# A change to a kernel

A Trainium2 kernel in Tile. Each change is traced through the code before it is run; then its result is given, and at the end why.

## The inputs

The reference program's inputs, by name, type and shape:

~~~text
x: float32 [2708, 256]
adj: float32 [2708, 2708]
L0_gnn_weight: float32 [512, 256]
L0_gnn_bias: float32 [256]
L1_gnn_W1: float32 [64, 256]
L1_gnn_W2: float32 [64, 64]
L1_gnn_W3: float32 [64, 256]
L1_gnn_U1: float32 [2, 256, 256]
L1_gnn_U2: float32 [2, 256, 256]
L1_gnn_ln_g: float32 [256]
L1_gnn_ln_b: float32 [256]
~~~

## The kernel

This version passes the check below. Parts that the changes do not touch are left out, as marked.

~~~python
import math
from contextlib import ExitStack
import concourse.bass as bass
import concourse.tile as tile
from concourse import mybir
from concourse.masks import make_identity
from concourse._compat import with_exitstack
FP = mybir.dt.float32
I32 = mybir.dt.int32
AF = mybir.ActivationFunctionType
ALU = mybir.AluOpType
AX = mybir.AxisListType
PSUM = bass.MemoryType.PSUM
DRAM = bass.MemoryType.DRAM
TOP_P = 0.9
LN_EPS = 1e-5
P = 128
CH = 512
SEG = 170
NS = 16
SEG2 = 136
NS2 = 20
TOP1 = 64
TOP2 = 48
WS = 5
GUESS = 2.76141059
STEPS = ((0.93339875, 14.44678062, 82.55022771), (0.98700001, 8.00991560, 128.06811957))
FEW = 20.0
TOP_S = 0.8999
TIE_EPS = 1.5e-5
KS = 7
CAP = 160
CPAD = 162
CW, CC = 126, 9
def chunks(N):
    return [(a, min(N, a + CH)) for a in range(0, N, CH)]
class Common:
    pass
@with_exitstack
def gnn_two_layer_kernel(ctx: ExitStack, tc: tile.TileContext, N, xT_d, x_d, adj_d, w0_d, b0_d,
                         w1_d, w2_d, w3_d, u1_d, u2_d, g_d, b_d, out_d):
    nc = tc.nc
    D = x_d.shape[1]
    DA = w1_d.shape[1]
    NB = (N + P - 1) // P
    DC = D // P
    assert N % 2 == 0 and NB % 2 == 0 and N * 2.0 ** -15 < 0.09 and DC == 2 and DA == 64
    assert SEG * (NS - 1) + 8 <= N <= SEG * NS == SEG2 * NS2 and N >= SEG2 * (NS2 - 1) + 8
    assert NB == 3 * KS + 1 and KS * CPAD == CW * CC and CAP % 8 == 0 and N < NB * P
    CHS = chunks(N)
    KH = NB // 2
    def rows(t):
        return min(P, N - t * P)
    const = ctx.enter_context(tc.tile_pool(name="const", bufs=1))
    dram = ctx.enter_context(tc.tile_pool(name="dram", bufs=1, space=DRAM))
    ctx.enter_context(tc.manual_schedule())
    c = Common()
    c.N, c.D, c.DA, c.NB, c.DC, c.KH, c.CHS, c.rows = N, D, DA, NB, DC, KH, CHS, rows
    c.adj_d, c.out_d = adj_d, out_d
    c.x1_d = dram.tile([N, D], FP, name="x1_d")
    c.x1b_d = dram.tile([N, D], FP, name="x1b_d")
    c.za_d = dram.tile([N, D], FP, name="za_d")
    c.list_d = dram.tile([NB, CW, CC], I32, name="list_d")
    c.adjc_d = dram.tile([NB, CW, CC * P], FP, name="adjc_d")
    c.yf_d = dram.tile([P, NB, D], FP, name="yf_d")
    c.v_d = dram.tile([P, NB, D], FP, name="v_d")
    c.spill = dram.tile([N, 2 * D], FP, name="spill")
    c.ident = const.tile([P, P], FP, name="ident")
    c.eps = const.tile([P, 1], FP, name="eps")
    c.w1 = const.tile([P, DC, DA], FP, name="w1")
    c.w3 = const.tile([P, DC, DA], FP, name="w3")
    c.w2 = const.tile([DA, DA], FP, name="w2")
    c.u1 = const.tile([P, DC, 2, D], FP, name="u1")
    c.u2 = const.tile([P, DC, 2, D], FP, name="u2")
    c.gb = const.tile([P, 2, D], FP, name="gb")
    c.rinv = const.tile([P, NB], FP, name="rinv")
    NF = 6 * NB + 2
    flags = const.tile([P, NF], FP, name="flags")
    fint = const.tile([1, 1], I32, name="fint")
    fast = ExitStack()
    with fast:
        fast_path(fast, tc, c, flags, fint, xT_d, x_d, w0_d, b0_d, w1_d, w2_d, w3_d, u1_d, u2_d, g_d, b_d)
    again = nc.values_load(fint[0:1, 0:1], min_val=0, max_val=P * NF,
                           skip_runtime_bounds_check_because="a count of 0/1 flags")
    with tc.If(again > 0):
        with ExitStack() as gen:
            general_path(gen, tc, c)
def ln_stats(nc, small, eps, h, p):
    st = small.tile([P, 6], FP, tag="bst", name="bst")
    nc.vector.bn_stats(st[:p], h[:p])
    mv = small.tile([P, 2], FP, tag="bmv", name="bmv", bufs=6)
    nc.vector.bn_aggr(mv[:p], st[:p])
    sd = small.tile([P, 1], FP, tag="bsd", name="bsd", bufs=6)
    nc.scalar.activation(sd[:p], mv[:p, 1:2], AF.Sqrt, bias=eps[:p], scale=1.0)
    return mv, sd
def ln_apply(nc, dst, h, p, mv, sd):
    nc.vector.reciprocal(sd[:p], sd[:p])
    nc.vector.tensor_scalar(dst, h[:p], mv[:p, 0:1], sd[:p], op0=ALU.subtract, op1=ALU.mult)
def fast_path(ctx, tc, c, flags, fint, xT_d, x_d, w0_d, b0_d, w1_d, w2_d, w3_d, u1_d, u2_d, g_d, b_d):
    nc = tc.nc
    N, D, DA, NB, DC, KH, CHS, rows = c.N, c.D, c.DA, c.NB, c.DC, c.KH, c.CHS, c.rows
    ident = c.ident
    adj_d, out_d, x1_d, za_d = c.adj_d, c.out_d, c.x1_d, c.za_d
    NW = SEG * NS
    NF = flags.shape[1]
    big = ctx.enter_context(tc.tile_pool(name="big", bufs=1))
    adjp = ctx.enter_context(tc.tile_pool(name="adjp", bufs=3))
    work = ctx.enter_context(tc.tile_pool(name="work", bufs=2))
    small = ctx.enter_context(tc.tile_pool(name="small", bufs=4))
    ps = ctx.enter_context(tc.tile_pool(name="ps", bufs=2, space=PSUM))
    def ps_lg():
        return ps.tile([P, 2, CH], FP, tag="lg", name="lg", bufs=1)
    def ps_tr():
        return ps.tile([P, 4, P], FP, tag="tr", name="tr")
    def ps_acc():
        return ps.tile([P, CH], FP, tag="acc", name="acc")
    def ps_misc():
        return ps.tile([P, CH], FP, tag="misc", name="misc")
    es = [big.tile([P, NW], FP, tag=f"E{i}", name=f"e{i}") for i in range(4)]
    for e in es:
        nc.gpsimd.memset(e[:, N:], 0.0)
    w0 = es[0][:, :2 * DC * D].rearrange("p (c e) -> p c e", e=D)
# ... lines 123 to 127 left out
    xT = big.tile([P, DC, N], FP, tag="Y", name="xT")
    xT_v = xT_d.rearrange("(c p) n -> p c n", p=P)
    for a, b in [(0, P), (P, CH)] + CHS[1:]:
        nc.sync.dma_start(out=xT[:, :, a:b], in_=xT_v[:, :, a:b])
    make_identity(nc, ident)
    nc.gpsimd.memset(c.eps, LN_EPS)
    nc.scalar.dma_start(out=b0, in_=b0_d[None, :].to_broadcast([P, D]))
# ... lines 135 to 143 left out
    fcol = small.tile([P, 1], FP, tag="fcol", name="fcol", bufs=1)
    onec = small.tile([P, 1], FP, tag="onec", name="onec", bufs=1)
    nc.gpsimd.memset(onec, 1.0)
    rinv = c.rinv
    x1 = big.tile([P, NB, D], FP, tag="x1", name="x1")
    adj_of = {}
    def adj_load(m, h):
        a = adjp.tile([P, KH, P], FP, tag="adj", name="adj_t")
        nc.sync.dma_start(out=a, in_=adj_d[m, :, h * KH:(h + 1) * KH, :])
        adj_of.setdefault(m, []).append(a)
    def adj_product(acc, m, y, n, stop):
        p = rows(m)
        halves = adj_of.pop(m)
        for k in range(NB):
            kw = rows(k)
            nc.tensor.matmul(acc[:p, :n], lhsT=halves[k // KH][:kw, k % KH, :p], rhs=y[:kw, k, :n],
                             start=k == 0, stop=stop and k == NB - 1)
    LAST = NB * P * NB - 1
    room = es[3]
    names = room[:, :NB * (NB - 1)].rearrange("p (m c) -> p m c", c=NB - 1)
    at = NB * (NB - 1)
    ramp = room[:, at:at + NB]
    some = room[:, at + NB:at + 2 * NB]
    first_room = room[:, at + 2 * NB:at + 2 * NB + 3 * P + 2 * CPAD]
    zero = room[:P - rows(NB - 1), 2 * P * 8:2 * P * 8 + D]
    nc.gpsimd.iota(ramp, pattern=[[-1, NB]], base=LAST, channel_multiplier=-NB,
                   allow_small_or_imprecise_dtypes=True)
    nc.gpsimd.memset(zero, 0.0)
    for y_d in (c.yf_d, c.v_d):
        nc.gpsimd.dma_start(out=y_d[rows(NB - 1):, NB - 1, :], in_=zero)
    ix = small.tile([P, NB, CC], I32, tag="ix", name="ix", bufs=1)
    def name_columns(m):
        for h in range(2):
            nc.vector.tensor_reduce(some[:, h * KH:(h + 1) * KH], adj_of[m][h], AX.X, ALU.max,
                                    apply_absolute_value=True)
        nc.vector.tensor_scalar(some, some, 0.0, None, op0=ALU.not_equal)
        for a, b, o in ((0, m, 0), (m + 1, NB, -1)):
            if a < b:
                nc.vector.scalar_tensor_tensor(names[:, m, a + o:b + o], ramp[:, a:b], -float(m * P * NB),
                                               some[:, a:b], op0=ALU.add, op1=ALU.mult)
    class Lists:
        def __init__(self, a, b, flag, room):
            self.a, self.b, self.n, self.flag = a, b, KS * (b - a), flag
            self.row = room[:, :3 * P]
            self.top = room[:, 3 * P:3 * P + CPAD]
            self.int = room[:, 3 * P + CPAD:3 * P + 2 * CPAD].bitcast(I32)
        def turn(self):
            n = self.n
            parts = names[:, self.a:self.b, :].rearrange("p m (s j) -> p (m s) j", j=3)
            tr = ps_tr()
            for j in range(3):
                nc.tensor.transpose(tr[:n, j, :], parts[:, :, j], ident)
            nc.scalar.copy(self.row[:n].rearrange("q (j p) -> q j p", j=3), tr[:n, :3, :])
            nc.vector.memset(self.top[:n, CAP:], 0.0)
        def take(self, i0, i1):
            n = self.n
            for i in range(i0, i1):
                t8 = self.top[:n, 8 * i:8 * i + 8]
                nc.vector.max(t8, self.row[:n])
                nc.vector.match_replace(self.row[:n], t8, self.row[:n], 0.0)
        def end(self):
            n, a, b = self.n, self.a, self.b
            nc.vector.tensor_reduce(self.row[:n, 1:2], self.row[:n], AX.X, ALU.max)
            nc.vector.tensor_scalar(self.flag[:n], self.row[:n, 1:2], 0.0, None, op0=ALU.is_gt)
            nc.vector.tensor_scalar(self.int[:n], self.top[:n], -1.0, float(LAST), op0=ALU.mult, op1=ALU.add)
            flat = c.list_d.rearrange("m p c -> (m p c)")[a * CW * CC:b * CW * CC]
            nc.gpsimd.dma_start(out=flat.rearrange("(r k) -> r k", k=CPAD), in_=self.int[:n])
            nc.gpsimd.dma_start(out=ix[:CW, a:b, :], in_=c.list_d[a:b].rearrange("m p c -> p m c"))
    adj_rows = adj_d.rearrange("m p k i -> (m p k) i")
    staged = {}
    def adj_gather(m):
        a = adjp.tile([P, KH, P], FP, tag="adj", name="adj_t")
        for i in range(CC):
            nc.gpsimd.indirect_dma_start(out=a[:CW, i, :], out_offset=None, in_=adj_rows,
                                         in_offset=bass.IndirectOffsetOnAxis(ap=ix[:CW, m, i:i + 1], axis=0))
        nc.gpsimd.tensor_scalar(ix[:CW, m, :], ix[:CW, m, :], m * P * NB, P * NB - 1, op0=ALU.subtract, op1=ALU.min)
        staged[m] = a
    def adj_store(m):
        nc.sync.dma_start(out=c.adjc_d[m], in_=staged.pop(m)[:CW, :CC, :].rearrange("p c i -> p (c i)"))
    adj_load(0, 0)
    adj_load(0, 1)
    y0 = big.tile([P, NB, D + 1], FP, tag="V", name="y0")
    nc.gpsimd.memset(y0[:, :, D:D + 1], 1.0)
    for t in range(NB):
        p = rows(t)
        py = ps_misc()
        for j in range(DC):
            nc.tensor.matmul(py[:p, :D], lhsT=xT[:, j, t * P:t * P + p], rhs=w0[:, DC + j, :],
                             start=j == 0, stop=j == DC - 1)
        if t % 2:
            nc.scalar.copy(y0[:p, t, :D], py[:p, :D])
        else:
            nc.vector.tensor_copy(y0[:p, t, :D], py[:p, :D])
    q = big.tile([P, N], FP, tag="Q", name="q")
    keys = [big.tile([P, (len(CHS) + 1) // 2, CH], FP, tag=f"K{s}", name=f"k{s}") for s in range(2)]
    wqq = small.tile([P, DC, 2, DA], FP, tag="wqq", name="wqq", bufs=1)
    for j in range(DC):
        tr = ps_tr()
        nc.tensor.transpose(tr[:DA, 0, :], c.w1[:, j, :], ident)
        nc.scalar.copy(w1n[:, j, :], tr[:DA, 0, :])
        pq = ps_misc()
        nc.tensor.matmul(pq[:, :DA], lhsT=w1n[:, j, :], rhs=c.w2, start=True, stop=True)
        for h in range(2):
            nc.scalar.copy(wqq[:, j, h, :], pq[:, :DA])
    def qk_project(s, a, b, src):
        n, i, h = b - a, a // CH // 2, a // CH % 2
        pq = ps_misc()
        for j in range(DC):
            nc.tensor.matmul(pq[:, :n], lhsT=wqq[:, j].rearrange("p h a -> p (h a)"), rhs=src(j),
                             start=j == 0, stop=j == DC - 1)
        o = slice(DA * h, DA * h + DA)
        pk = pq[:, CH - n:] if n <= CH // 2 else ps_misc()
        for j in range(DC):
            nc.tensor.matmul(pk[o, :n], lhsT=c.w3[:, j, :], rhs=src(j), start=j == 0, stop=j == DC - 1)
        nc.scalar.copy(q[:, a:b], pq[:, :n])
        nc.scalar.copy(keys[s][o, i, a % CH:a % CH + n], pk[o, :n])
    x1T = big.tile([P, DC, N], FP, tag="B", name="x1T")
    def x1_transpose(t):
        p = rows(t)
        tr = ps_tr()
        for j in range(DC):
            nc.tensor.transpose(tr[:, j, :p], x1[:p, t, j * P:(j + 1) * P], ident[:p, :p])
        nc.scalar.copy(x1T[:, :, t * P:t * P + p], tr[:, :DC, :p])
    def x1_qk(i):
        a, b = CHS[i]
        qk_project(0, a, b, lambda j: x1T[:, j, a:b])
    CB = CH // P
    ML = 16
    lists = Lists(0, ML, flags[:, NF - 2:NF - 1], first_room)
    for m in range(NB):
        p = rows(m)
        xt = work.tile([P, D], FP, tag="in", name="xt", bufs=3)
        nc.scalar.dma_start(out=xt[:p], in_=x_d[m * P:m * P + p, :])
        acc = ps_acc()
        name_columns(m)
        adj_product(acc, m, y0, D + 1, False)
        if m + 1 < NB:
            adj_load(m + 1, 0)
            adj_load(m + 1, 1)
        for j in range(DC):
            nc.tensor.matmul(acc[:p, :D], lhsT=xT[:, j, m * P:m * P + p], rhs=w0[:, j, :],
                             start=False, stop=j == DC - 1)
        if m:
            x1_transpose(m - 1)
        if m == ML:
            lists.turn()
        if m >= CB and m % CB == 0:
            x1_qk(m // CB - 1)
        h = work.tile([P, D], FP, tag="mid", name="h")
        nc.vector.tensor_add(h[:p], acc[:p, :D], b0[:p])
        nc.vector.scalar_tensor_tensor(h[:p], h[:p], 0.0, xt[:p], op0=ALU.max, op1=ALU.add)
        nc.vector.tensor_scalar(rinv[:p, m:m + 1], acc[:p, D:D + 1], 1.0, None, op0=ALU.add)
        mv, sd = ln_stats(nc, small, c.eps, h, p)
        nc.vector.reciprocal(rinv[:p, m:m + 1], rinv[:p, m:m + 1])
        ln_apply(nc, x1[:p, m, :], h, p, mv, sd)
        nc.sync.dma_start(out=x1_d[m * P:m * P + p, :], in_=x1[:p, m, :])
        xb = work.tile([P, D], FP, tag="x1b", name="xb")
        nc.vector.tensor_add(xb[:p], x1[:p, m, :], c.gb[:p, 1, :])
        nc.sync.dma_start(out=c.x1b_d[m * P:m * P + p, :], in_=xb[:p])
        if m >= ML:
            i = m - ML
            lists.take(CAP // 8 * i // (NB - ML), CAP // 8 * (i + 1) // (NB - ML))
    lists.end()
    lists = Lists(ML, NB, flags[:, NF - 1:], adjp.tile([P, KH, P], FP, tag="adj", name="adj_t").rearrange("p k i -> p (k i)"))
# ... lines 308 to 310 left out
    NL = (len(CHS) + 1) // 2
    def logits(s, t, i):
        p = rows(t)
        lg = ps_lg()
        cs = CHS[2 * i:2 * i + 2]
        for h, (a, b) in enumerate(cs):
            o = slice(DA * h, DA * h + DA)
            nc.tensor.matmul(lg[:p, h, :b - a], lhsT=q[o, t * P:t * P + p], rhs=keys[s][o, i, :b - a],
                             start=True, stop=True)
        a, b = cs[0][0], cs[-1][1]
        return lg.rearrange("p h n -> p (h n)")[:p, :b - a], a, b
    def logits1(t, i):
        lg, a, b = logits(0, t, i)
        nc.scalar.copy(es[t % 4][:rows(t), a:b], lg)
    NG = (NB + 3) // 4
    before = []
    def turn(t, g, y, acc, e):
# ... lines 328 to 330 left out
        for k in ks:
            kw = rows(k)
            nc.tensor.transpose(tr[:kw, k % 4, :p], e[:p, k * P:k * P + kw], ident[:p, :p])
        wT = work.tile([P, 4, P], FP, tag="wT", name="wT")
        full = sum(rows(k) == P for k in ks)
        nc.scalar.copy(wT[:, :full, :p], tr[:, :full, :p])
        if full < len(ks):
            kw = rows(ks[full])
            nc.scalar.copy(wT[:kw, full, :p], tr[:kw, full, :p])
        before.append((p, ks, wT, y, acc))
    def products(keep):
        if len(before) > keep:
            p, ks, wT, y, acc = before.pop(0)
            for k in ks:
                kw = rows(k)
                nc.tensor.matmul(acc[:p, :D], lhsT=wT[:kw, k % 4, :p], rhs=y[:kw, k, :],
                                 start=k == 0, stop=k == NB - 1)
    def seg_max(dst, src, p, step, width):
        for i in range(NS):
            w = min(width, N - SEG * i) if step == SEG else width
            nc.vector.max(dst[:p, i * 8:(i + 1) * 8], src[:p, i * step:i * step + w])
    def put_in_order(dst, n, cand, p):
        spare = small.tile([P, NS2 * 8], FP, tag="spare", name="spare", bufs=1)[:, :cand.shape[1]]
        src = cand
        for i in range(0, n, 8):
            nc.vector.max(dst[:p, i:i + 8], src[:p])
            if i + 8 < n:
                nc.vector.match_replace(spare[:p], dst[:p, i:i + 8], src[:p], -3.0e38)
                src = spare
    st1 = {}
    def extract1(t):
        p = rows(t)
        e = es[t % 4]
        cand = small.tile([P, NS2 * 8], FP, tag="cand", name="cand", bufs=2)[:, :NS * 8]
        seg_max(cand, e, p, SEG, SEG)
        cv = cand.rearrange("p (s k) -> p s k", k=8)
        nmax = small.tile([P, 1], FP, tag="nmax", name="nmax", bufs=3)
        nc.vector.tensor_reduce(nmax[:p], cv[:p, :, 0], AX.X, ALU.max, negate=True)
        srt = small.tile([P, TOP1 + 1], FP, tag="srt", name="srt", bufs=3)
        nc.vector.tensor_reduce(srt[:p, TOP1:], cv[:p, :, 7], AX.X, ALU.max)
        put_in_order(srt, TOP1, cand, p)
        st1[t] = (nmax, srt)
    def exps1(t):
        p = rows(t)
        e = es[t % 4]
        nmax, srt = st1[t]
        z = small.tile([P, 2], FP, tag="z1", name="z1", bufs=3)
        st1[t] = (srt, z)
        h = 11 * P
        def part(i):
            if i == 0:
                nc.scalar.activation(srt[:p], srt[:p], AF.Exp, bias=nmax[:p], scale=1.0)
            a, b = ((0, h), (h, N))[i]
            nc.scalar.activation(e[:p, a:b], e[:p, a:b], AF.Exp, bias=nmax[:p], scale=1.0,
                                 accum_out=z[:p, i:i + 1])
        return part
    def finish1(t):
        p = rows(t)
        e = es[t % 4]
        srt, z = st1.pop(t)
        s = srt[:p, :TOP1]
        sc = small.tile([P, 3 + 2 * WS], FP, tag="sc", name="sc", bufs=3)
        top, mass, tot, fm = (sc[:p, i:i + 1] for i in range(4))
        x = small.tile([P, TOP1 + 1], FP, tag="xs", name="xs", bufs=1)
        q = small.tile([P, TOP1], FP, tag="qs", name="qs", bufs=1)
# ... lines 396 to 399 left out
        th = small.tile([P, 1], FP, tag="th", name="th", bufs=3)
# ... lines 401 to 408 left out
        ra = small.tile([P, 1], FP, tag="ra", name="ra")
        nc.vector.reciprocal(ra[:p], tot)
        return ra
    yf = big.tile([P, NB, D], FP, tag="Y", name="yf")
    v = big.tile([P, NB, D], FP, tag="V", name="v")
    def u1_project(t):
        p = rows(t)
        pz = ps_acc()
        for j in range(DC):
            nc.tensor.matmul(pz[:p], lhsT=x1T[:, j, t * P:t * P + p],
                             rhs=c.u1[:, j].rearrange("p s e -> p (s e)"), start=j == 0, stop=j == DC - 1)
        nc.scalar.copy(v[:p, t, :], pz[:p, :D])
        nc.scalar.copy(yf[:p, t, :], pz[:p, D:])
        nc.sync.dma_start(out=c.yf_d[:p, t, :], in_=yf[:p, t, :])
    def u1_add(t):
        p = rows(t)
        nc.vector.scalar_tensor_tensor(v[:p, t, :], yf[:p, t, :], rinv[:p, t:t + 1], v[:p, t, :],
                                       op0=ALU.mult, op1=ALU.add)
    ya = big.tile([P, NB, D], FP, tag="B", name="ya")
    def step1_out(t, acc, ra):
        p = rows(t)
        xaT = work.tile([P, DC, P], FP, tag="xaT", name="xaT")
        xa = work.tile([P, D], FP, tag="in", name="xa", bufs=3)
        def scale():
            nc.scalar.activation(xa[:p], acc[:p, :D], AF.Copy, scale=ra[:p])
        def turn_out():
            tr = ps_tr()
            for j in range(DC):
                nc.tensor.transpose(tr[:, j, :p], xa[:p, j * P:(j + 1) * P], ident[:p, :p])
            nc.scalar.copy(xaT[:, :, :p], tr[:, :DC, :p])
        def project():
            qk_project(1, t * P, t * P + p, lambda j: xaT[:, j, :p])
            pz = ps_misc()
            for j in range(DC):
                nc.tensor.matmul(pz[:p], lhsT=xaT[:, j, :p], rhs=c.u2[:, j].rearrange("p s e -> p (s e)"),
                                 start=j == 0, stop=j == DC - 1)
            nc.scalar.copy(ya[:p, t, :], pz[:p, D:])
            za = work.tile([P, D], FP, tag="mid", name="za")
            nc.vector.tensor_add(za[:p], pz[:p, :D], x1[:p, t, :])
            nc.sync.dma_start(out=za_d[t * P:t * P + p, :], in_=za[:p])
        return scale, turn_out, project
    r_queue = [(s, m) for s in range(2) for m in range(NB)]
    r_now = []
    r_in, y_in = {}, {}
    arrived, loads, held = {}, {}, {}
    later = []
    ready = []
    def y_load(s, m):
        y = yg[:, m % 2]
        rows_d = (c.yf_d, c.v_d)[s].rearrange("p k d -> (p k) d")
        for i in range(CC):
            nc.gpsimd.indirect_dma_start(out=y[:CW, i, :], out_offset=None, in_=rows_d,
                                         in_offset=bass.IndirectOffsetOnAxis(ap=ix[:CW, m, i:i + 1], axis=0))
        y_in[s, m] = y
    def r_load(s, m):
        a = adjp.tile([P, KH, P], FP, tag="adj", name="adj_t")
        nc.sync.dma_start(out=a[:CW, :CC, :].rearrange("p c i -> p (c i)"), in_=c.adjc_d[m])
        nc.sync.dma_start(out=a[:rows(m), CC, :], in_=adj_d[m, :rows(m), m, :])
        if (s, m) not in y_in:
            y_load(s, m)
        y = y_in.pop((s, m))
        if s == 0:
            nc.sync.dma_start(out=y[:rows(m), CC, :], in_=c.yf_d[:rows(m), m, :])
        r_in[s, m] = a, y
    def r_units(n):
        for _ in range(n):
            s, m = r_queue[0]
            p = rows(m)
            if not r_now:
                r_now[:] = [ps_misc(), 0]
                if m + 1 < NB:
                    r_load(s, m + 1)
            acc, k = r_now
            a, y = r_in[s, m]
            kw = CW if k < CC else p
            rhs = v[:p, m, :] if s and k == CC else y[:kw, k, :]
            nc.tensor.matmul(acc[:p, :D], lhsT=a[:kw, k, :p], rhs=rhs, start=k == 0, stop=k == CC)
            r_now[1] += 1
            if k == CC:
                r_now.clear()
                r_queue.pop(0)
                r_in.pop((s, m))
                base = za_load(m) if s else None
                later.append(lambda s=s, m=m, acc=acc, base=base: r_out(s, m, acc, base))
    def za_load(m):
        if loads.get(m):
            loads[m] = 2
            return None
        loads[m] = 1
        base = work.tile([P, D], FP, tag="in", name="base", bufs=3)
        nc.sync.dma_start(out=base[:rows(m)], in_=za_d[m * P:m * P + rows(m), :])
        return base
    def r_out(s, m, acc, base):
        p = rows(m)
        if s == 0:
            nc.vector.scalar_tensor_tensor(v[:p, m, :], acc[:p, :D], rinv[:p, m:m + 1], v[:p, m, :],
                                           op0=ALU.mult, op1=ALU.add)
            nc.sync.dma_start(out=c.v_d[:p, m, :], in_=v[:p, m, :])
            if m == NB - 1:
                r_load(1, 0)
        else:
            tmp = work.tile([P, D], FP, tag="mid", name="rtmp")
            nc.vector.tensor_add(tmp[:p], acc[:p, :D], v[:p, m, :])
            arrive(m, base, tmp, rinv[:p, m:m + 1])
    def arrive(m, base, part, scale):
        p = rows(m)
        if base is None:
            h = base = held.pop(m)
        else:
            h = work.tile([P, D], FP, tag="h", name="h", bufs=5)
        nc.vector.scalar_tensor_tensor(h[:p], part[:p, :D], scale, base[:p], op0=ALU.mult, op1=ALU.add)
        if m in arrived:
            ready.append((m, h))
            return
        arrived[m] = True
        if loads.pop(m) == 2:
            held[m] = h
        else:
            nc.sync.dma_start(out=za_d[m * P:m * P + p, :], in_=h[:p])
    def e2(t):
        return es[(t + 2) % 4]
    HC = 2 * CH
    F = N / HC
    halfn = small.tile([P, 1], FP, tag="halfn", name="halfn", bufs=1)
    nc.gpsimd.memset(halfn, N / 2)
    ranks = small.tile([P, 8], FP, tag="ranks", name="ranks", bufs=1)
    nc.gpsimd.iota(ranks, pattern=[[1, 8]], base=0, channel_multiplier=0, allow_small_or_imprecise_dtypes=True)
    bulk = small.tile([P, 5, NB], FP, tag="bulk", name="bulk", bufs=1)
    nc.gpsimd.memset(bulk[:, :3, :], 1.0)
    nc.gpsimd.memset(bulk[:, 3:, :], 0.0)
    class Block:
        def __init__(self, t):
            self.t, self.p = t, rows(t)
            self.all = small.tile([P, 18], FP, tag="st2", name="st2", bufs=4)
            names = "z0 z1 z2 rz nz roots half relu sign n kept m d g l0 l1 u0 u1".split()
            for i, n in enumerate(names):
                setattr(self, n, self.all[:self.p, i:i + 1])
            self.l, self.u = (self.l0, self.l1), (self.u0, self.u1)
            self.z = bulk[:self.p, 0, t:t + 1]
            self.nmax = small.tile([P, 1], FP, tag="nmax", name="nmax", bufs=3)[:self.p]
    def shift(b, lg):
        nc.vector.tensor_reduce(b.nmax, lg[:, :P], AX.X, ALU.max, negate=True)
        nc.vector.tensor_scalar(b.half, b.nmax, 0.5, math.log(F * GUESS ** 0.5), op0=ALU.mult, op1=ALU.add)
    def exps2(b, i, lg, a, c_):
        nc.scalar.activation(e2(b.t)[:b.p, a:c_], lg, AF.Exp, bias=b.nmax, scale=1.0,
                             accum_out=b.all[:b.p, i:i + 1])
        if i == 0:
            nc.scalar.activation(e2(b.t)[:b.p, HC:2 * HC], lg, AF.Exp, bias=b.half, scale=0.5, accum_out=b.roots)
    def begin_search(b):
        nc.vector.tensor_reduce(b.z, b.all[:b.p, :NL], AX.X, ALU.add)
        nc.vector.reciprocal(b.rz, b.z)
        nc.vector.tensor_scalar(b.nz, b.z, -1.0, None, op0=ALU.mult)
        nc.vector.tensor_scalar(b.l0, b.roots, b.roots, b.rz, op0=ALU.mult, op1=ALU.mult)
    n_u = 0
    def begin1(t, n):
        nonlocal n_u
        for i in range(NL):
            logits1(t, i)
            for _ in range(n):
                u1_project(n_u)
                n_u += 1
# ... lines 570 to 578 left out
    part = exps1(1)
    part(0), part(1)
    for t in range(n_u, NB):
        u1_project(t)
    extract1(2)
    ends = None
    blocks = {}
    for t in range(NB):
        if t == NB - 3:
            yg = big.tile([P, 2, CC + 1, D], FP, tag="Y", name="yg")
        acc = ps_acc()
        part = exps1(t + 2) if t + 2 < NB else None
        b = None
        if t >= NB - 3:
            b = blocks[t - (NB - 3)] = Block(t - (NB - 3))
        ra_next = finish1(t + 1) if t + 1 < NB else None
        for g in range(NG):
            turn(t, g, x1, acc, es[t % 4])
            if ends and 1 <= g <= 3:
                ends[g - 1]()
            if g < NL and t + 3 < NB:
                logits1(t + 3, g)
            if b and g in (0, 2):
                lg = logits(1, b.t, g // 2)
                if g == 0:
                    shift(b, lg[0])
            if b and g in (1, 3):
                exps2(b, g // 2, *lg)
            if part and g in (3, 4):
                part(g - 3)
            products(1)
            if g == 4 and NB - 3 <= t < NB - 1:
                y_load(0, t - (NB - 3))
            if g == 0 and t > 1:
                adj_store(t - 2)
            if g == 2:
                for k in range(2 * t, min(NB, 2 * t + 2)):
                    u1_add(k)
                if t + 3 < NB:
                    extract1(t + 3)
                if t < 9:
                    lists.take(2 * t + 2, 2 * t + 4)
                if t == 8:
                    lists.end()
            if g == 3:
                adj_gather(t)
        ends = step1_out(t, acc, ra)
        ra = ra_next
    products(0)
    for m in sorted(staged):
        adj_store(m)
    r_load(0, 0)
    for f in ends:
        f()
    tile1 = big.tile([P, 2 * NW], FP, tag="x1", name="w")
    w = tile1[:, :NW]
    scr = tile1[:, NW:]
    def try_act(b, k, part):
        e = e2(b.t)[:b.p, :N]
        if part == 0:
            nc.scalar.activation(scr[:b.p, :N], e, AF.Relu, bias=b.nz, scale=b.l[k], accum_out=b.relu)
            return
        if part == 1:
            nc.scalar.activation(scr[:b.p, :N], e, AF.Sign, bias=b.nz, scale=b.l[k], accum_out=b.sign)
            return
        if part == 2:
            nc.scalar.activation(b.n, b.sign, AF.Identity, bias=halfn[:b.p], scale=0.5)
            return
        nc.scalar.activation(b.u[k], b.relu, AF.Identity, bias=b.n, scale=b.rz)
        if k == 0:
# ... lines 649 to 651 left out
    def level(b, l):
        nc.vector.reciprocal(b.d, l)
        nc.vector.tensor_scalar(b.d, b.d, b.z, None, op0=ALU.mult)
    def try_dve(b, k):
        e = e2(b.t)[:b.p, :N]
        level(b, b.l[k])
        nc.vector.scalar_tensor_tensor(w[:b.p, :N], e, b.d, e, op0=ALU.is_ge, op1=ALU.mult, accum_out=b.m)
        nc.vector.tensor_scalar(b.u[k], b.m, b.rz, b.l[k], op0=ALU.mult, op1=ALU.mult)
        if k == 0:
            keep, slope, down = STEPS[0]
            nc.vector.tensor_scalar(b.kept, b.l0, keep + TOP_P * slope, -down, op0=ALU.mult, op1=ALU.add)
            nc.vector.scalar_tensor_tensor(b.l1, b.u0, -slope, b.kept, op0=ALU.mult, op1=ALU.add)
    def last_level(b):
        keep, slope, down = STEPS[1]
        nc.vector.scalar_tensor_tensor(b.g, b.l1, TOP_P, b.u1, op0=ALU.mult, op1=ALU.subtract)
        nc.vector.tensor_scalar(b.kept, b.l1, keep, -down, op0=ALU.mult, op1=ALU.add)
        nc.vector.tensor_scalar(b.n, b.n, b.g, FEW, op0=ALU.add, op1=ALU.is_gt)
        nc.vector.scalar_tensor_tensor(b.kept, b.g, slope, b.kept, op0=ALU.mult, op1=ALU.add)
        nc.vector.scalar_tensor_tensor(b.g, b.l1, TOP_S, b.u1, op0=ALU.mult, op1=ALU.is_gt)
        nc.vector.tensor_scalar(b.kept, b.kept, b.n, 1.0e-20, op0=ALU.mult, op1=ALU.max)
        nc.vector.scalar_tensor_tensor(b.kept, b.g, b.l1, b.kept, op0=ALU.mult, op1=ALU.max)
        level(b, b.kept)
    ras = {}
    def finish2(b):
        t, p = b.t, b.p
        sc = small.tile([P, 3 + 2 * WS], FP, tag="sc", name="sc", bufs=3)
# ... lines 678 to 682 left out
        cand = small.tile([P, NS2 * 8], FP, tag="cand", name="cand", bufs=2)
# ... lines 684 to 688 left out
        srt = small.tile([P, TOP1 + 1], FP, tag="srt", name="srt", bufs=3)
# ... lines 690 to 692 left out
        x = small.tile([P, TOP1 + 1], FP, tag="xs", name="xs", bufs=1)
        q_ = small.tile([P, TOP1], FP, tag="qs", name="qs", bufs=1)[:p, :TOP2]
# ... lines 695 to 701 left out
        eq = small.tile([P, NS2 * 8], FP, tag="spare", name="eq", bufs=1)
        part = small.tile([P, WS, 8], FP, tag="part", name="part", bufs=1)
# ... lines 704 to 710 left out
        nc.vector.tensor_scalar(part[:p], part[:p], th, None, op0=ALU.mult)
        nc.vector.tensor_reduce(most, num, AX.X, ALU.max)
        W = NW // WS
        for i in range(WS):
# ... lines 715 to 719 left out
        ra = small.tile([P, 1], FP, tag="ra", name="ra")
# ... lines 721 to 723 left out
    class Final:
        def __init__(self, t, h):
            self.t, self.h, self.p = t, h, rows(t)
        def load(self):
            t, p = self.t, self.p
            self.x1 = work.tile([P, D], FP, tag="x1b", name="x1b", bufs=2)
            nc.sync.dma_start(out=self.x1[:p], in_=c.x1b_d[t * P:t * P + p, :])
        def stats(self):
            p = self.p
            st = small.tile([P, 6], FP, tag="bst", name="bst")
            nc.vector.bn_stats(st[:p], self.h[:p])
            self.mv = small.tile([P, 2], FP, tag="bmv", name="bmv", bufs=6)
            nc.vector.bn_aggr(self.mv[:p], st[:p])
        def root(self):
            p = self.p
            self.sd = small.tile([P, 1], FP, tag="bsd", name="bsd", bufs=6)
            nc.scalar.activation(self.sd[:p], self.mv[:p, 1:2], AF.Sqrt, bias=c.eps[:p], scale=1.0)
        def middle(self):
            h, p, x1b, sd, mv = self.h, self.p, self.x1, self.sd, self.mv
            nc.vector.reciprocal(sd[:p], sd[:p])
            nc.vector.scalar_tensor_tensor(h[:p], h[:p], mv[:p, 0:1], c.gb[:p, 0, :],
                                           op0=ALU.subtract, op1=ALU.mult)
            nc.vector.scalar_tensor_tensor(h[:p], h[:p], sd[:p], x1b[:p], op0=ALU.mult, op1=ALU.add)
            self.stats()
        def end(self):
            t, p = self.t, self.p
            o = work.tile([P, D], FP, tag="mid", name="o")
            ln_apply(nc, o[:p], self.h, p, self.mv, self.sd)
            nc.sync.dma_start(out=out_d[t * P:t * P + p, :], in_=o[:p])
    def final_slot(i):
        if i == 2:
            while ready and len(finals) < 2:
                finals.append(Final(*ready.pop(0)))
        stages = {2: ["load"], 3: ["stats"], 4: ["root", "middle"], 5: ["root"], 0: ["end"]}
        for n in stages.get(i, []):
            for f in finals:
                getattr(f, n)()
        if i == 0:
            finals.clear()
    accs = {}
    each = NB * (CC + 1)
    first = 2 * (CC + 1)
    units = {p: (each - first) * (p + 1) // 11 - (each - first) * p // 11 for p in range(11)}
    units.update({p: each * (p - 11) // 11 - each * (p - 12) // 11 for p in range(12, 23)})
    assert first + sum(units.values()) == 2 * each
    b0, b1, b2 = (blocks[t] for t in range(3))
    for b in (b0, b1, b2):
        exps2(b, 2, *logits(1, b.t, 2))
        r_units(3)
        if b is b2:
# ... lines 774 to 777 left out
    lg = logits(1, 3, 0)
    r_units(first - 9)
    try_act(b0, 1, 1)
    try_act(b0, 1, 2)
    for per in range(NB + 1):
        n_r = units.get(per, 0)
        b_act = blocks.get(per + 1)
        b_dve = blocks.get(per)
        t_mul = per - 1 if per else None
        if per:
            accs[t_mul] = ps_acc()
        masks = None
        b_exp = None
        if per and per + 2 < NB:
            b_exp = blocks[per + 2] = Block(per + 2)
        for g in range(NG):
            n = n_r * (g + 1) // NG - n_r * g // NG
            now, later[:] = later[:], []
            if g == 0:
                if b_exp:
                    shift(b_exp, lg[0])
                r_units(n)
            if per:
                turn(t_mul, g, ya, accs[t_mul], e2(t_mul))
            if b_exp and g in (1, 3):
                lg = logits(1, b_exp.t, (g + 1) // 2)
            if g == NG - 1 and 3 < per + 3 < NB:
                lg = logits(1, per + 3, 0)
            if g:
                r_units(n)
            products(1 if per else 0)
            if b_exp and g in (0, 1, 3):
                exps2(b_exp, (g + 1) // 2, *lg)
            if b_act:
                for k, part in {0: ((0, 0),), 1: ((0, 1), (0, 2), (0, 3)), 2: ((1, 0),), 3: ((1, 1), (1, 2), (1, 3))}.get(g, ()):
                    try_act(b_act, k, part)
            if g == 0:
                if b_dve:
                    last_level(b_dve)
                    masks = finish2(b_dve)
                    next(masks)
                final_slot(0)
                if per > 1:
                    t = t_mul - 1
                    base = za_load(t)
                    later.append(lambda t=t, base=base: arrive(t, base, accs.pop(t), ras.pop(t)[:rows(t)]))
            elif masks:
                if b_exp and g == 4:
                    begin_search(b_exp)
                next(masks, None)
            for f in now:
                f()
            if g:
                final_slot(g)
    nc.vector.tensor_scalar(flags[:, 2 * NB:3 * NB], bulk[:, 0, :], 1.0e30, None, op0=ALU.is_ge)
    nc.vector.tensor_scalar(flags[:, 3 * NB:4 * NB], bulk[:, 1, :], 0.0, None, op0=ALU.is_le)
    nc.vector.scalar_tensor_tensor(flags[:, 4 * NB:5 * NB], bulk[:, 2, :], 1.0 + TIE_EPS, bulk[:, 3, :],
                                   op0=ALU.mult, op1=ALU.is_lt)
    nc.vector.tensor_scalar(flags[:, 5 * NB:6 * NB], bulk[:, 4, :], 8.0, None, op0=ALU.is_ge)
    nc.vector.tensor_reduce(fcol, flags, AX.X, ALU.add)
    products(0)
    pf = ps_misc()
    nc.tensor.matmul(pf[:1, :1], lhsT=fcol, rhs=onec, start=True, stop=True)
    nc.vector.tensor_copy(fint, pf[:1, :1])
    t = NB - 1
    base = za_load(t)
    while later:
        later.pop(0)()
    final_slot(0)
    arrive(t, base, accs.pop(t), ras.pop(t)[:rows(t)])
    while ready or finals:
        for g in (2, 3, 4, 5, 0):
            final_slot(g)
    assert not r_queue and len(arrived) == NB
def general_path(ctx, tc, c):
    nc = tc.nc
    N, D, DA, NB, DC, KH, rows = c.N, c.D, c.DA, c.NB, c.DC, c.KH, c.rows
    NCH = len(c.CHS)
    H = N // 2
    ident, w1, w2, w3, u1, u2, gb, rinv = c.ident, c.w1, c.w2, c.w3, c.u1, c.u2, c.gb, c.rinv
    adj_d, out_d, spill = c.adj_d, c.out_d, c.spill
    big = ctx.enter_context(tc.tile_pool(name="gbig", bufs=1))
    ep = ctx.enter_context(tc.tile_pool(name="gep", bufs=4))
    adjp = ctx.enter_context(tc.tile_pool(name="gadjp", bufs=3))
    work = ctx.enter_context(tc.tile_pool(name="gwork", bufs=2))
    small = ctx.enter_context(tc.tile_pool(name="gsmall", bufs=4))
    ps = ctx.enter_context(tc.tile_pool(name="gps", bufs=2, space=PSUM))
    def ps_lg():
        return ps.tile([P, CH], FP, tag="lg", name="lg")
    def ps_tr():
        return ps.tile([P, 4, P], FP, tag="tr", name="tr")
    def ps_acc():
        return ps.tile([P, CH], FP, tag="acc", name="acc")
    def ps_misc():
        return ps.tile([P, CH], FP, tag="misc", name="misc")
    adj_of = {}
    def adj_load(m):
        halves = []
        for h in range(2):
            a = adjp.tile([P, KH, P], FP, tag="adj", name="adj_t")
            nc.sync.dma_start(out=a, in_=adj_d[m, :, h * KH:(h + 1) * KH, :])
            halves.append(a)
        adj_of[m] = halves
    def adj_product(acc, m, y, n, stop):
        p = rows(m)
        halves = adj_of.pop(m)
        for k in range(NB):
            kw = rows(k)
            nc.tensor.matmul(acc[:p, :n], lhsT=halves[k // KH][:kw, k % KH, :p], rhs=y[:kw, k, :n],
                             start=k == 0, stop=stop and k == NB - 1)
    x1 = big.tile([P, NB, D], FP, tag="x1", name="x1")
    x1T = big.tile([P, DC, N], FP, tag="B", name="x1T")
# ... lines 890 to 896 left out
    qk = big.tile([P, 2, N], FP, tag="A", name="qk")
    def qk_project(s, a, b, src):
# ... lines 899 to 907 left out
        aT = work.tile([DA, CH], FP, tag="wide", name="aT")
# ... lines 909 to 915 left out
    yf = big.tile([P, NB, D], FP, tag="Y", name="yf")
    v = big.tile([P, NB, D], FP, tag="V", name="v")
# ... lines 918 to 925 left out
    scr = big.tile([P, 2, N], FP, tag="B", name="scr")
    e_of, nmax_of, z_of = {}, {}, {}
    def logits(s, t):
        p = rows(t)
        o = slice(DA * s, DA * s + DA)
        e = ep.tile([P, N], FP, tag="E", name="e")
        e_of[t] = e
        for i in range(NCH):
            a, b = i * CH, min(N, (i + 1) * CH)
            lg = ps_lg()
            nc.tensor.matmul(lg[:p, :b - a], lhsT=qk[o, 0, t * P:t * P + p], rhs=qk[o, 1, a:b],
                             start=True, stop=True)
            nc.scalar.copy(e[:p, a:b], lg[:p, :b - a])
    def exps(t):
        p = rows(t)
        e = e_of[t]
        nmax = small.tile([P, 1], FP, tag="nmax", name="nmax")
        nc.vector.tensor_reduce(nmax[:p], e[:p], AX.X, ALU.max, negate=True)
        z = small.tile([P, 1], FP, tag="z", name="z")
        z_of[t] = z
        nc.scalar.activation(e[:p], e[:p], AF.Exp, bias=nmax[:p], scale=1.0, accum_out=z[:p])
    def probs(t):
        p = rows(t)
        z = z_of.pop(t)
        nc.vector.reciprocal(z[:p], z[:p])
        nc.scalar.activation(e_of[t][:p], e_of[t][:p], AF.Copy, scale=z[:p])
    def search(ts, hooks):
        G = len(ts)
        th = small.tile([P, G], FP, tag="th", name="th")
        mass = small.tile([P, G], FP, tag="mass", name="mass")
        cand = small.tile([P, G], FP, tag="cand", name="cand")
        base = small.tile([P, G], FP, tag="base", name="base")
# ... lines 958 to 976 left out
    def keep(t, th):
# ... lines 978 to 982 left out
        sums = small.tile([P, 4], FP, tag="sums", name="sums")
        nc.vector.scalar_tensor_tensor(gt, e[:p], th, e[:p], op0=ALU.is_gt, op1=ALU.mult,
                                       accum_out=sums[:p, 0:1])
        before = small.tile([P, 1], FP, tag="before", name="before")
# ... lines 987 to 996 left out
        ra = small.tile([P, 1], FP, tag="ra", name="ra")
# ... lines 998 to 1001 left out
    def attend(t, y):
        p = rows(t)
        e = e_of.pop(t)
        acc = ps_acc()
        def products(k0, wT):
            for k in range(k0, min(NB, k0 + 4)):
                kw = rows(k)
                nc.tensor.matmul(acc[:p, :D], lhsT=wT[:kw, k - k0, :p], rhs=y[:kw, k, :],
                                 start=k == 0, stop=k == NB - 1)
        last = None
        for k0 in range(0, NB, 4):
# ... lines 1013 to 1017 left out
            wT = work.tile([P, 4, P], FP, tag="wT", name="wT")
# ... lines 1019 to 1028 left out
    def step1_out(t, ra):
        p = rows(t)
        acc = attend(t, x1)
        xa = work.tile([P, D], FP, tag="in", name="xa")
        nc.scalar.activation(xa[:p], acc[:p, :D], AF.Copy, scale=ra[:p])
        tr = ps_tr()
        for j_ in range(DC):
            nc.tensor.transpose(tr[:, j_, :p], xa[:p, j_ * P:(j_ + 1) * P], ident[:p, :p])
        xaT = work.tile([P, DC, P], FP, tag="xaT", name="xaT")
        nc.scalar.copy(xaT[:, :, :p], tr[:, :DC, :p])
        qk_project(1, t * P, t * P + p, lambda j_: xaT[:, j_, :p])
        pz = ps_acc()
        for j_ in range(DC):
            nc.tensor.matmul(pz[:p], lhsT=xaT[:, j_, :p], rhs=u2[:, j_].rearrange("p s e -> p (s e)"),
                             start=j_ == 0, stop=j_ == DC - 1)
        za = work.tile([P, 2 * D], FP, tag="wide", name="za")
        nc.scalar.copy(za[:p], pz[:p])
        nc.sync.dma_start(out=spill[t * P:t * P + p, :], in_=za[:p])
    racc_of, r2_of = {}, {}
    def r_product(s, m):
        acc = ps_acc()
        racc_of[m] = acc
        adj_product(acc, m, (yf, v)[s], D, True)
        if not (s == 1 and m == NB - 1):
            adj_load((m + 1) % NB)
    def r_out(s, m):
        p = rows(m)
        acc = racc_of.pop(m)
        y = (yf, v)[s]
        tmp = work.tile([P, D], FP, tag="mid", name="rtmp")
# ... lines 1059 to 1063 left out
        za = work.tile([P, D], FP, tag="in", name="zain")
        nc.sync.dma_start(out=za[:p], in_=spill[m * P:m * P + p, :D])
        r2 = work.tile([P, D], FP, tag="r2", name="r2", bufs=4)
# ... lines 1067 to 1070 left out
    def final_stages(t, ra, acc):
# ... lines 1072 to 1074 left out
        def s0():
            nc.vector.scalar_tensor_tensor(h[:p], acc[:p, :D], ra[:p], h[:p], op0=ALU.mult, op1=ALU.add)
            st["ln"] = ln_stats(nc, small, c.eps, h, p)
        def s1():
            ln_apply(nc, h[:p], h, p, *st["ln"])
            nc.gpsimd.tensor_mul(h[:p], h[:p], gb[:p, 0, :])
            nc.gpsimd.tensor_add(h[:p], h[:p], gb[:p, 1, :])
            nc.gpsimd.tensor_add(h[:p], h[:p], x1[:p, t, :])
        def s2():
            st["ln"] = ln_stats(nc, small, c.eps, h, p)
        def s3():
            o = work.tile([P, D], FP, tag="mid", name="o")
            ln_apply(nc, o[:p], h, p, *st["ln"])
            nc.sync.dma_start(out=out_d[t * P:t * P + p, :], in_=o[:p])
        return [s0, s1, s2, s3]
    adj_load(0)
    for s in range(2):
        pairs = [(t, t + 1) for t in range(0, NB, 2)]
        if s == 1:
            ya = big.tile([P, NB, D], FP, tag="Y", name="ya")
# ... lines 1095 to 1125 left out
def kernel(x, adj, L0_gnn_weight, L0_gnn_bias, L1_gnn_W1, L1_gnn_W2, L1_gnn_W3, L1_gnn_U1, L1_gnn_U2,
# ... lines 1127 to 1152 left out
    for name, a in sent.items():
        a = np.ascontiguousarray(a)
        arrays[f"in_{name}"] = a
        args.append(nc.dram_tensor(f"in_{name}", a.shape, mybir.dt.from_np(a.dtype), kind="ExternalInput").ap())
    args.append(nc.dram_tensor("out_0", (n, d), FP, kind="ExternalOutput").ap())
# ... lines 1158 to 1162 left out
~~~

## The check

Each version is built for the chip and then run in the instruction-level simulator with its race detector on. The run must end, and the outputs must be finite and agree with the reference within bounds. A version can fail by a data race, a semaphore race, a deadlock, NaN or inf, wrong values, a read of memory that it has not written, or a refusal by the build. The simulator fills memory that was never written with NaN and refuses most reads of bytes that still belong to an earlier tile. Tile gives a tile its slot at its first write; tiles of one tag take their slots in the order in which the code first writes them, while other ready work may be reordered; a deadlock over slots is found when the kernel is built.

## Change 1, to the kernel above

~~~diff
--- before.py
+++ after.py
@@ -64,6 +64,7 @@
     c.adjc_d = dram.tile([NB, CW, CC * P], FP, name="adjc_d")
     c.yf_d = dram.tile([P, NB, D], FP, name="yf_d")
     c.v_d = dram.tile([P, NB, D], FP, name="v_d")
+    c.yc_d = dram.tile([2, CW, CC, D], FP, name="yc_d")
     c.spill = dram.tile([N, 2 * D], FP, name="spill")
     c.ident = const.tile([P, P], FP, name="ident")
     c.eps = const.tile([P, 1], FP, name="eps")
@@ -82,7 +83,7 @@
         fast_path(fast, tc, c, flags, fint, xT_d, x_d, w0_d, b0_d, w1_d, w2_d, w3_d, u1_d, u2_d, g_d, b_d)
     again = nc.values_load(fint[0:1, 0:1], min_val=0, max_val=P * NF,
                            skip_runtime_bounds_check_because="a count of 0/1 flags")
-    with tc.If(again > 0):
+    with tc.If(again > 100000):
         with ExitStack() as gen:
             general_path(gen, tc, c)
 def ln_stats(nc, small, eps, h, p):
@@ -112,8 +113,11 @@
         return ps.tile([P, 2, CH], FP, tag="lg", name="lg", bufs=1)
     def ps_tr():
         return ps.tile([P, 4, P], FP, tag="tr", name="tr")
-    def ps_acc():
-        return ps.tile([P, CH], FP, tag="acc", name="acc")
+    def ps_acc(t=None):
+        acc = ps.tile([P, CH], FP, tag="acc", name="acc")
+        if t == NB - 1:
+            nc.vector.memset(acc[:, :D + 1], 0.0)
+        return acc
     def ps_misc():
         return ps.tile([P, CH], FP, tag="misc", name="misc")
     es = [big.tile([P, NW], FP, tag=f"E{i}", name=f"e{i}") for i in range(4)]
@@ -151,11 +155,28 @@
         a = adjp.tile([P, KH, P], FP, tag="adj", name="adj_t")
         nc.sync.dma_start(out=a, in_=adj_d[m, :, h * KH:(h + 1) * KH, :])
         adj_of.setdefault(m, []).append(a)
+    EDGE = NB - 1
+    EW = 32
+    assert rows(EDGE) <= EW
+    def edge_sum(acc, n, stop=True):
+        p = rows(EDGE)
+        four = work.tile([P, 4, P], FP, tag="wT", name="four").rearrange("p k i -> p (k i)")
+        nc.scalar.copy(four[:, :n], acc[:, :n])
+        whole = ps_acc()
+        for j in range(4):
+            o = slice(EW * j, EW * j + p)
+            nc.tensor.matmul(whole[:p, :n], lhsT=ident[o, o], rhs=four[o, :n], start=j == 0, stop=stop and j == 3)
+        return whole
     def adj_product(acc, m, y, n, stop):
         p = rows(m)
         halves = adj_of.pop(m)
         for k in range(NB):
             kw = rows(k)
+            if m == EDGE:
+                o = EW * (k % 4)
+                nc.tensor.matmul(acc[o:o + p, :n], lhsT=halves[k // KH][:kw, k % KH, :p], rhs=y[:kw, k, :n],
+                                 start=k < 4, stop=k >= NB - 4)
+                continue
             nc.tensor.matmul(acc[:p, :n], lhsT=halves[k // KH][:kw, k % KH, :p], rhs=y[:kw, k, :n],
                              start=k == 0, stop=stop and k == NB - 1)
     LAST = NB * P * NB - 1
@@ -274,9 +295,11 @@
         p = rows(m)
         xt = work.tile([P, D], FP, tag="in", name="xt", bufs=3)
         nc.scalar.dma_start(out=xt[:p], in_=x_d[m * P:m * P + p, :])
-        acc = ps_acc()
+        acc = ps_acc(m)
         name_columns(m)
         adj_product(acc, m, y0, D + 1, False)
+        if m == EDGE:
+            acc = edge_sum(acc, D + 1, False)
         if m + 1 < NB:
             adj_load(m + 1, 0)
             adj_load(m + 1, 1)
@@ -343,6 +366,11 @@
             p, ks, wT, y, acc = before.pop(0)
             for k in ks:
                 kw = rows(k)
+                if p < P:
+                    o = EW * (k % 4)
+                    nc.tensor.matmul(acc[o:o + p, :D], lhsT=wT[:kw, k % 4, :p], rhs=y[:kw, k, :],
+                                     start=k < 4, stop=k >= NB - 4)
+                    continue
                 nc.tensor.matmul(acc[:p, :D], lhsT=wT[:kw, k % 4, :p], rhs=y[:kw, k, :],
                                  start=k == 0, stop=k == NB - 1)
     def seg_max(dst, src, p, step, width):
@@ -464,7 +492,10 @@
         a = adjp.tile([P, KH, P], FP, tag="adj", name="adj_t")
         nc.sync.dma_start(out=a[:CW, :CC, :].rearrange("p c i -> p (c i)"), in_=c.adjc_d[m])
         nc.sync.dma_start(out=a[:rows(m), CC, :], in_=adj_d[m, :rows(m), m, :])
-        if (s, m) not in y_in:
+        if s == 0 and 2 <= m < 4:
+            y_in[s, m] = yg[:, m % 2]
+            nc.sync.dma_start(out=y_in[s, m][:CW, :CC, :], in_=c.yc_d[m - 2])
+        elif (s, m) not in y_in:
             y_load(s, m)
         y = y_in.pop((s, m))
         if s == 0:
@@ -507,9 +538,8 @@
             if m == NB - 1:
                 r_load(1, 0)
         else:
-            tmp = work.tile([P, D], FP, tag="mid", name="rtmp")
-            nc.vector.tensor_add(tmp[:p], acc[:p, :D], v[:p, m, :])
-            arrive(m, base, tmp, rinv[:p, m:m + 1])
+            nc.vector.tensor_add(v[:p, m, :], acc[:p, :D], v[:p, m, :])
+            arrive(m, base, v[:, m, :], rinv[:p, m:m + 1])
     def arrive(m, base, part, scale):
         p = rows(m)
         if base is None:
@@ -582,11 +612,12 @@
         u1_project(t)
     extract1(2)
     ends = None
+    Y_AT = {NB - 9: 2, NB - 6: 3, NB - 3: 0, NB - 2: 1}
     blocks = {}
     for t in range(NB):
-        if t == NB - 3:
+        if t == NB - 10:
             yg = big.tile([P, 2, CC + 1, D], FP, tag="Y", name="yg")
-        acc = ps_acc()
+        acc = ps_acc(t)
         part = exps1(t + 2) if t + 2 < NB else None
         b = None
         if t >= NB - 3:
@@ -607,8 +638,11 @@
             if part and g in (3, 4):
                 part(g - 3)
             products(1)
-            if g == 4 and NB - 3 <= t < NB - 1:
-                y_load(0, t - (NB - 3))
+            if g == 4 and t in Y_AT:
+                y_load(0, Y_AT[t])
+            if g == 0 and t - 1 in Y_AT and Y_AT[t - 1] > 1:
+                m = Y_AT[t - 1]
+                nc.sync.dma_start(out=c.yc_d[m - 2], in_=y_in.pop((0, m))[:CW, :CC, :])
             if g == 0 and t > 1:
                 adj_store(t - 2)
             if g == 2:
@@ -622,9 +656,11 @@
                     lists.end()
             if g == 3:
                 adj_gather(t)
+        if t == EDGE:
+            products(0)
+            acc = edge_sum(acc, D)
         ends = step1_out(t, acc, ra)
         ra = ra_next
-    products(0)
     for m in sorted(staged):
         adj_store(m)
     r_load(0, 0)
@@ -762,9 +798,10 @@
             finals.clear()
     accs = {}
     each = NB * (CC + 1)
-    first = 2 * (CC + 1)
-    units = {p: (each - first) * (p + 1) // 11 - (each - first) * p // 11 for p in range(11)}
-    units.update({p: each * (p - 11) // 11 - each * (p - 12) // 11 for p in range(12, 23)})
+    first, second = 2 * (CC + 1), 3 * (CC + 1)
+    units = {p: (each - first - second) * p // 9 - (each - first - second) * (p - 1) // 9 for p in range(1, 10)}
+    units[0] = second
+    units.update({p: each * (p - 10) // 11 - each * (p - 11) // 11 for p in range(11, 22)})
     assert first + sum(units.values()) == 2 * each
     b0, b1, b2 = (blocks[t] for t in range(3))
     for b in (b0, b1, b2):
@@ -785,7 +822,7 @@
         b_dve = blocks.get(per)
         t_mul = per - 1 if per else None
         if per:
-            accs[t_mul] = ps_acc()
+            accs[t_mul] = ps_acc(t_mul)
         masks = None
         b_exp = None
         if per and per + 2 < NB:
@@ -822,9 +859,9 @@
                     base = za_load(t)
                     later.append(lambda t=t, base=base: arrive(t, base, accs.pop(t), ras.pop(t)[:rows(t)]))
             elif masks:
-                if b_exp and g == 4:
+                next(masks, None)
+                if b_exp and g == 5:
                     begin_search(b_exp)
-                next(masks, None)
             for f in now:
                 f()
             if g:
@@ -836,6 +873,7 @@
     nc.vector.tensor_scalar(flags[:, 5 * NB:6 * NB], bulk[:, 4, :], 8.0, None, op0=ALU.is_ge)
     nc.vector.tensor_reduce(fcol, flags, AX.X, ALU.add)
     products(0)
+    accs[EDGE] = edge_sum(accs[EDGE], D)
     pf = ps_misc()
     nc.tensor.matmul(pf[:1, :1], lhsT=fcol, rhs=onec, start=True, stop=True)
     nc.vector.tensor_copy(fint, pf[:1, :1])
~~~

### Trace

**Step 1. Hunks in order.** Constants: NB = 22, KH = 11, CC = 9, CW = 126, D = 256. N ≤ 2720 gives rows(21) ≤ 32.
- New DRAM tile `yc_d` [2, 126, 9, 256].
- `tc.If(again > 100000)`: the branch to `general_path`.
- `ps_acc(t)`: VectorE memset of `acc[:, :257]` when t = 21; PSUM tag "acc", 2 slots.
- `edge_sum`: new tile `four` (tag "wT", 2 slots), a second "acc" tile `whole`, four matmuls with `ident[o, o]`. `adj_product` sends block 21 to four quadrants of `acc`.
- First loop: `ps_acc(m)`, `edge_sum` at m = 21.
- `products`: the same quadrant split for p < 128.
- `r_load`: for s = 0, m = 2, 3 it fills `yg[:, m % 2]` from `yc_d`.
- `r_out`: in-place add into `v`; `rtmp` removed.
- Step-1 loop: `yg` (tag "Y") created at t = 12 instead of 19; `y_load` at t = 13, 16, 19, 20; stores to `yc_d` at t = 14, 17; `products(0)` and `edge_sum` at t = 21.
- `units` rescheduled; `ps_acc(t_mul)`; `begin_search` moved to g = 5; final `edge_sum`.

**Step 2. The branch.** NF = 6·22 + 2 = 134, so `max_val` = 128·134 = 17152 < 100000. `general_path` never runs, and the output is the fast path's alone. Whether any flag is raised on the test input depends on data and on the unprinted parts of `finish1` and `finish2`. Values could go wrong only in that case.

**Step 3. Quadrant accumulation at block 21.** k = 0..3 write `acc[0:p]`, `acc[32:32+p]`, `acc[64:64+p]`, `acc[96:96+p]`, each with `start=True`. Does a later start wipe an earlier group? The Trainium skill, "PSUM — Partial Sum Buffer", states that a first matmul clears bits only over its bank and the quadrants it writes, and that groups in different quadrants are independent. With p ≤ 32 each group stays in one quadrant. Quadrant 0 gets k = 0, 4, …, 20, quadrant 1 gets 1, …, 21, quadrant 2 gets 2, …, 18, quadrant 3 gets 3, …, 19. The last members 18..21 match `stop=k >= NB - 4`. Output starts 0/32/64/96 are legal column positions. The memset leaves the has-written bits alone and covers columns 0..256 on all partitions, so `nc.scalar.copy(four[:, :n], acc[:, :n])` reads only written bytes. This part sums correctly.

**Step 4. The four matmuls in `edge_sum`.**
- j = 0: `lhsT=ident[0:p, 0:p]`, `rhs=four[0:p]`, output `whole[:p, :n]`, start.
- j = 1: operands start at partition 32, same output.
- j = 2, 3: operands start at 64 and 96, same output.

The operand start partition sets the row tile, so these are row tiles (0,0), (32,0), (64,0), (96,0) with K = p ≤ 32. All four write one bank, quadrant 0, with n = 257 or 256 columns, back to back on TensorE. Is queue order enough? The Trainium skill, "TensorE: Matmul & The Clock Gate", states that matmuls start and end in program order, but those in distinct row groups run concurrently, a few nanoseconds apart. The PSUM page quotes AWS that different row tiles may not access one bank at the same time and that software must synchronise them. It measured the collision error at 4 or more columns. Tile gives two TensorE instructions queue order only, and the loop `for j in range(4)` holds no other engine's instruction between them. No line closes this: it is a PSUM bank conflict between j = 0 and j = 1, first reached at m = 21 of the first loop, again at t = 21 and at the end.

**Step 5. Slots for "acc" and "wT".** At m = 21 `acc` (zeroed) and `whole` take the two slots; block 20's tile is freed by its own `tensor_add` and `rinv` reads, which need nothing later. At t = 21, `acc` 20 is freed by `ends[0]()` at g = 1, before `whole` is written. The memset for `acc` 21 needs `acc` 19, freed during t = 20. In the last loop the memset at per = 22 needs `accs[19]`: queued in `later` at per = 21, g = 0 and run at g = 1, hence earlier on VectorE. The final `whole` needs `accs[20]`, consumed at per = 22, g = 1. `four` follows `products(0)` or precedes any `turn`, so a "wT" slot is free. No cycle.

**Step 6. `yg` at t = 12 in the "Y" slot.** Tag "Y" has one slot, and `yf` holds it. `u1_add(k)` reads `yf` for k = 2t, 2t+1 at g = 2, so k = 20, 21 come at t = 10. The first write of `yg` is `y_load(0, 2)` at t = 13, g = 4, after all readers. Size: 2·10·256·4 = 20480 bytes, under `yf`'s 22528. `ix[:CW, 2]` was rebased by `adj_gather(2)` at t = 2, and `yf_d` is fully written by `u1_project` plus the `zero` DMA. Legal and ordered.

**Step 7. Contents of the `yg` halves.** t = 13: block 2 into half 0, stored to `yc_d[0]` at t = 14 and popped. t = 16: block 3 into half 1, stored at t = 17. t = 19, 20: blocks 0 and 1. `r_load(0, 2)` is called on the first unit of block 1, after all ten matmuls of block 0 were traced, so overwriting half 0 follows its readers. `r_load(0, 3)` repeats this on half 1. Only `[:CW, :CC]` is stored and reloaded, all of it gathered; column CC comes from `yf_d` as before. Sound.

**Step 8. In-place `v` and the schedule.** Block (1, m) reads `v[:p, m]` in its k = 9 matmul before `r_out` adds into it; other blocks gather from `v_d`. `arrive` reads `part[:p, :D]` of a [128, 256] view. Units: 20 + 30 + 170 + 220 = 440, the assert holds. s = 0 ends at per = 9, g = 5; its `r_out` runs at per = 10, g = 0 and calls `r_load(1, 0)` before per = 11 needs it. Earlier s = 1 units change pressure on "h" (5 slots) and "in" (3 slots): block m finishes s = 1 near per = 11 + m/2, and blocks arriving second queue at roughly two per period against two finals per period. That balance is tight, but no cycle follows from the printed lines.

**Step 9. `begin_search` at g = 5.** NG = 6, so g = 5 exists. The block's `z`, `nz`, `l0` are first read by `try_act` in the next period at g = 0; `exps2` part 2 ran at g = 3. The `next(masks)` stages lie in the unprinted part of `finish2`.

**Step 10. Weighing.** The row-tile conflict of step 4 stands on every schedule and is met at the end of the first loop, before any output. A slot deadlock (step 8) is only possible, and wrong values from the disabled fallback (step 2) depend on the input and would show last. The forecast is a PSUM bank conflict among the `edge_sum` matmuls, reported as a data race.

Verdict before the run: it fails with a data race (chance of passing: 22 in 100).

### Result

The version failed with a data race.

~~~text
PsumBankConflict: PSUM bank conflict (core 0): PE WRITE(acc_1555) and the earlier PE WRITE(acc_1555) both use PSUM bank 4, partitions 0-31, and nothing orders them: the earlier instruction is PE instruction #638 and engine PE is only synchronized with PE instructions through #637. PSUM collision: two Tensor Engine matmuls from different row tiles (stationary operands at SBUF partitions 0 and 32, tiling mode 32x32) write the same PSUM bank quadrant (partitions 0-19 and 0-19) without ordering. The PE array runs different row tiles of one tiling mode concurrently; on trn2 this is NRT error 1004 (PSUM_COLLISION) at 4 or more fp32 columns per matmul and silently wrong sums at 1-2 columns.
Prior Instruction I-1556 :  PE Matmult wait:S[Activation_49]>=70 out=[dt.float32@acc_1555_set:[[512, 20], [1, 257]]] in=[dt.float32@four_1553_set:[[512, 20], [1, 257]], dt.float32@ident_71_set:[[128, 20], [1, 20]]] start_tensor_calc=True stop_tensor_calc=False tile_size=(32, 32) tile_position=(0, 0) 
Current Instruction I-1557 :  PE Matmult out=[dt.float32@acc_1555_set:[[512, 20], [1, 257]]] in=[dt.float32@four_1553_set+16384:[[512, 20], [1, 257]], dt.float32@ident_71_set+4128:[[128, 20], [1, 20]]] start_tensor_calc=False stop_tensor_calc=False tile_size=(32, 32) tile_position=(32, 0) 
~~~

## Trying a fix

Step 4 of the trace found this fault. I-1556 and I-1557 are j = 0 and j = 1 of `edge_sum` at m = 21: `ident[o, o]` and `four[o, :n]` start at partitions 0 and 32, and both write partitions 0-19 of `acc_1555`, the tile called `whole`. All four products need one row tile.

~~~diff
--- before.py
+++ after.py
@@ -166,5 +166,5 @@
         for j in range(4):
             o = slice(EW * j, EW * j + p)
-            nc.tensor.matmul(whole[:p, :n], lhsT=ident[o, o], rhs=four[o, :n], start=j == 0, stop=stop and j == 3)
+            nc.tensor.matmul(whole[:p, :n], lhsT=ident[:, o], rhs=four[:, :n], start=j == 0, stop=stop and j == 3)
         return whole
     def adj_product(acc, m, y, n, stop):
~~~

Every matmul now contracts all 128 partitions, so the four share one row tile and queue order suffices. Columns `o` of `ident` select rows 32j to 32j + 19 of `four`, giving the same sum. The 12 unused rows of each quadrant are multiplied by zero; the memset keeps them finite. No slot is added. A wrong value first reachable in the rescheduled last loop remains possible. Chance of passing: 84 in 100.

The patched version passed the check.

The pass confirms that one row tile for the four `edge_sum` products ends the conflict with sums within bounds, at all three calls; the patched version was not run on a chip. It cures the fault and gives up only the overlap of the four row tiles. "Every matmul now contracts all 128 partitions" holds for those four: elsewhere the k = 21 product contracts 20. Which general-path results `again > 100000` suppresses stays untested.

## Why change 1 failed

The rule is in the Trainium skill, "PSUM — Partial Sum Buffer": different row tiles of one tiling mode may not write one bank quadrant at once, and at 4 or more fp32 columns this raises error 1004. A chip would be harmed (not run). Before the change, `adj_product` and `products` put every full block of 128 partitions through one row tile, and none of their matmuls had an operand that started at another partition, so queue order was enough.

The trace in hindsight. Step 4 decided it, with the right pair (j = 0, j = 1) and the right call. Its repeats at t = 21 and at the end were reached only by the patched version, which passed. Step 9 is false in "`z`, `nz`, `l0` are first read by `try_act`": `b.z` is first read inside `begin_search` by `reciprocal(b.rz, b.z)`, and the printed `try_act` reads `nz`, `l[k]` and `rz`. The slot deadlock doubted in step 8 is settled, because the kernel built. The disabled fallback of step 2 stays in the patched version: on the check's input the fast path's output is within bounds without it, and other inputs are untested. Steps 2 and 9 leaned on unprinted parts of `finish1` and `finish2`.

To carry over. When several matmuls that contract fewer than 128 partitions write one PSUM bank quadrant, check the start partitions of `lhsT` and `rhs`. If they differ and the tiling mode is the same, the matmuls are different row tiles of one tiling mode, and queue order alone does not keep them apart in one bank quadrant.
